# A change to a kernel

A Trainium2 kernel in raw Bass. Each change is traced through the code before it is run; then its result is given, and at the end why.

## The inputs

The reference program's inputs, by name, type and shape:

~~~text
x: float32 [16, 256, 512]
ctx_2048: float32 [16, 256, 512]
mask_BxS2_ik0: int32 [16, 256]
mask_BxS2_bf1: bool [16, 256]
L0_xattn_q_w: float32 [512, 512]
L0_xattn_q_b: float32 [512]
L0_xattn_kv_w: float32 [512, 1024]
L0_xattn_kv_b: float32 [1024]
L0_xattn_out_w: float32 [512, 512]
L0_xattn_out_b: float32 [512]
L0_xattn_postnorm_w: float32 [512]
L0_xattn_mlp_w1: float32 [512, 2048]
L0_xattn_mlp_b1: float32 [2048]
L0_xattn_mlp_w2: float32 [2048, 512]
L0_xattn_mlp_b2: float32 [512]
L1_xattn_Wq: float32 [512, 512]
L1_xattn_Wk: float32 [512, 512]
L1_xattn_Wv: float32 [512, 512]
L1_xattn_Wo: float32 [512, 512]
L1_xattn_ln_gamma: float32 [512]
L1_xattn_ln_beta: float32 [512]
L1_xattn_gate: float32 [1]
~~~

## The kernel

This version passes the check below. Parts that the changes do not touch are left out, as marked.

~~~python
import concourse.bass as bass
from concourse import mybir
from contextlib import ExitStack
F32 = mybir.dt.float32
F32R = mybir.dt.float32r
ALU = mybir.AluOpType
ACT = mybir.ActivationFunctionType
AXIS_X = mybir.AxisListType.X
P = 128
B = 16
S = 256
D = 512
FB = D // P
HEADS = 16
DH = D // HEADS
HG = P // DH
QT = S // P
HIDDEN = 4 * D
MB = HIDDEN // P
SPLIT = 3
MASK_ROW = SPLIT * DH
SHIFT_ROW = MASK_ROW + 1
ROWS_MAX = SHIFT_ROW
ROWS_ALL = SHIFT_ROW + 2
# ... lines 25 to 27 left out
def at_least(eng, sem, value):
    if not (isinstance(value, int) and value <= 0):
        eng.wait_ge(sem, value)
def f32(ap):
    return ap.bitcast(F32)
def product(pe, out, left, right, start, stop):
    (left_h, left_l), (right_h, right_l) = left, right
    pe.matmul(out, left_l, right_h, start=start, stop=False)
    pe.matmul(out, left_h, right_l, start=False, stop=False)
    return pe.matmul(out, left_h, right_h, start=False, stop=stop)
def make_identity(pool, ident, done):
    pool.memset(ident[:, :], 0.0).then_inc(done, 1)
    pool.wait_ge(done, 1)
    pool.affine_select(out=ident[:, :], in_=ident[:, :], compare_op=ALU.not_equal, fill=1.0,
                       base=0, pattern=[[-1, P]], channel_multiplier=1).then_inc(done, 1)
def attention_layer(nc, layer, query_src, key_src, mask_src, weights, vectors, residual_src,
                    mask_rows, result):
    first = layer == 0
    KEYS = 2 * S if first else S
    KB = KEYS // P
    KEY_COL = 0 if first else S
    SCALE = 1.0 / DH if first else DH ** -0.5
    HEADS_PER_STEP = 1 if first else 2
    STEPS = HEADS // HEADS_PER_STEP
# ... lines 52 to 59 stand in the diff
    out_view = None if first else result.rearrange("b (t p) d -> b p t d", p=P)
    ctx = ExitStack()
    with ctx:
        def sb(name, shape, dt=F32):
            return ctx.enter_context(nc.sbuf_tensor(f"l{layer}_{name}", shape, dt))
        def pb(name, shape):
            return ctx.enter_context(nc.psum_tensor(f"l{layer}_{name}", shape, F32))
        def sem(name):
            return ctx.enter_context(nc.semaphore(f"l{layer}_{name}"))
        wq = [sb(f"wq_{p}", [P, FB, D], F32R) for p in "hl"]
        wk = [sb(f"wk_{p}", [P, FB, D], F32R) for p in "hl"]
        wv = [sb(f"wv_{p}", [P, FB, D], F32R) for p in "hl"]
# ... lines 72 to 92 stand in the diff
        if first:
            nT = sb("nT", [P, FB, S])
            squares = nT[:, :, :].rearrange("p (t a) s -> p t (a s)", t=QT)
            bq, bk, bv, post_w = (sb(n, [P, FB]) for n in ("bq", "bk", "bv", "post_w"))
# ... lines 97 to 108 left out
        item_ps = [pb(f"item_ps{n}", [P, D]) for n in range(2)]
        score_ps = pb("score_ps", [P, 4, 512])
        o_ps = [pb(f"o_ps{n}", [P, D]) for n in range(2)]
        ident_made, const_made = sem("ident_made"), sem("const_made")
        raw_loaded = [sem(f"raw_loaded{n}") for n in range(2)]
        w_turned, w_high, w_low = sem("w_turned"), sem("w_high"), sem("w_low")
        vec_loaded, mask_loaded, mask_made, mask_stored = (
            sem(n) for n in ("vec_loaded", "mask_loaded", "mask_made", "mask_stored"))
        setup_step = sem("setup_step")
        tokens_loaded, item_done, high_done, low_done, part_done = (
# ... lines 119 to 132 stand in the diff
            sem(n) for n in ("mean_sq_done", "rstd_step", "rstd_done", "norm_done", "norm_turned",
                             "nT_done", "stored"))
        stage = [probs, tokens]
        def stage_2d(n):
            return stage[n][:, :, :].rearrange("p a b -> p (a b)")
        if first:
# ... lines 139 to 147 left out
            for u, w, scale in ((2, wq, SCALE), (3, wo, 1.0)):
                src = stage_2d(u % 2).rearrange("p (f n) -> p f n", f=FB)
                split_ops.append((u, src, [t[:, :, :] for t in w], scale))
        else:
            raw = [weights[n].rearrange("(f p) n -> p f n", p=P) for n in ("q", "k", "v", "o")]
            split_ops = []
            for u, (w, scale) in enumerate(((wq, SCALE), (wk, 1.0), (wv, 1.0), (wo, 1.0))):
                for f in range(FB):
                    n = FB * u + f
                    split_ops.append((u, item_ps[n % 2][:, :], [t[:, f, :] for t in w], scale))
        last_op_of = [max(n for n, op in enumerate(split_ops) if op[0] == u) for u in range(len(raw))]
# ... lines 159 to 168 stand in the diff
            if first:
                kvb = vectors["kv_b"].rearrange("(f p two) -> p f two", p=P, two=2)
                return [(bq[:, :], column(vectors["q_b"])), (bk[:, :], kvb[:, :, 0]), (bv[:, :], kvb[:, :, 1]),
                        (post_w[:, :], column(vectors["post_w"])),
                        (bo[:, :], vectors["out_b"].partition_broadcast(P))]
# ... lines 174 to 193 stand in the diff
            with nc.allow_non_contiguous_dma(reason="per-feature vectors, once"):
                for dst, src in vectors_to_load():
                    sp.dma_start(dst, src).then_inc(vec_loaded, 16)
# ... lines 197 to 204 left out
                sp.dma_start(raw_view(u), raw[u]).then_inc(raw_loaded[u % 2], 16)
            sp.wait_ge(mask_made, 1)
            sp.dma_start(mask_rows, mask_tile[:, :]).then_inc(mask_stored, 16)
# ... lines 208 to 264 stand in the diff
                    pool.tensor_tensor(stat[:, t, 1:2], stat[:, t, 1:2], eps[:, 0:1], ALU.add).then_inc(rstd_step, 1)
                pool.wait_ge(rstd_step, QT * (b + 1))
                for t in range(QT):
                    n = pool.tensor_tensor(stat[:, t, 2:3], stat[:, t, 1:2], half_power[:, 0:1], ALU.pow)
                n.then_inc(ln_rstd_done, 1)
            def iteration(p, a):
                if first and a is not None:
                    pool.wait_ge(rows_loaded, 16 * (a + 1))
                    for t in range(QT):
                        n = pool.tensor_tensor(rows[:, t, :], rows[:, t, :], bo[:, :], ALU.add)
                    n.then_inc(rows_biased, 1)
                    pool.wait_ge(mean_sq_done, a + 1)
                    pool.tensor_tensor(stat[:, :, 1], stat[:, :, 0], eps[:, :], ALU.add).then_inc(rstd_step, 1)
                    pool.wait_ge(rstd_step, a + 1)
                    for t in range(QT):
                        n = pool.tensor_tensor(stat[:, t, 2:3], stat[:, t, 1:2], half_power[:, 0:1], ALU.pow)
                    n.then_inc(rstd_done, 1)
                if not first and p is not None and not (isinstance(p, int) and p == B - 1):
                    ln_rstd(p + 1)
# ... lines 284 to 293 left out
        def _(act):
            for n, (u, src, (high, _low), scale) in enumerate(split_ops):
# ... lines 296 to 299 left out
                act.activation(high, src, ACT.Copy, scale=scale).then_inc(w_high, 1)
# ... lines 301 to 305 left out
            def high(b, k):
                act.wait_ge(item_done, ITEMS * b + k + 1)
                ps, done = item_ps[k % 2], ITEMS * b + k + 1
                if k < NT:
                    at_least(act, v_done, KB * b)
                    if first:
                        n = act.activation(hT[0][:, k, :], ps[:, :], ACT.Copy)
                    else:
                        act.activation(hT[0][:, k, 0:S], ps[:, 0:S], ACT.Copy)
                        n = act.activation(hT[0][:, k, S:2 * S], ps[:, S:2 * S], ACT.Identity,
# ... lines 316 to 337 stand in the diff
                    act.wait_ge(pv_done, PSTEPS * a + s - 1)
                act.activation(probs[:, s % 2, :].rearrange("p (a b) -> p a b", a=2),
                               score_ps[:, 2 * (s % 2):2 * (s % 2) + 2, :], ACT.Exp).then_inc(probs_ready, 1)
            def o_high(a, g):
                act.wait_ge(o_norm_done, FB * a + g + 1)
                at_least(act, out_done, a)
                if first:
                    n = act.activation(oT[0][:, g, :], o_norm[:, g % 2, :], ACT.Identity, bias=bv[:, g:g + 1])
# ... lines 346 to 371 stand in the diff
            iteration(None, B - 1)
        @block.vector
        def _(dve):
# ... lines 375 to 382 left out
            for n, (u, src, (high, low), scale) in enumerate(split_ops):
                dve.wait_ge(w_high, n + 1)
                dve.scalar_tensor_tensor(low, src, scale, f32(high), ALU.mult, ALU.subtract).then_inc(w_low, 1)
            dve.wait_ge(vec_loaded, 16 * VECTORS)
            if first:
                dve.tensor_scalar(bq[:, :], bq[:, :], SCALE, None, ALU.mult).then_inc(setup_step, 1)
                dve.wait_ge(setup_step, 1)
            else:
# ... lines 391 to 394 left out
                dve.reciprocal(any_inv[:, :], any_key[:, :]).then_inc(part_done, 1)
                dve.wait_ge(part_done, 3)
                dve.wait_ge(setup_step, 1)
                dve.scalar_tensor_tensor(gate_b[:, :], any_key[:, :], tanh_gate[:, 0:1], any_inv[:, :],
                                         ALU.mult, ALU.mult).then_inc(part_done, 1)
# ... lines 400 to 416 left out
            def low(b, k):
                dve.wait_ge(high_done, ITEMS * b + k + 1)
                ps = item_ps[k % 2]
                if k < NT:
                    if first:
                        n = dve.tensor_tensor(hT[1][:, k, :], ps[:, :], f32(hT[0][:, k, :]), ALU.subtract)
                    else:
                        dve.tensor_scalar(aT[:, k % 2, :], ps[:, S:2 * S], gamma[:, k:k + 1], beta[:, k:k + 1],
                                          ALU.mult, ALU.add).then_inc(part_done, 1)
                        dve.tensor_tensor(hT[1][:, k, 0:S], ps[:, 0:S], f32(hT[0][:, k, 0:S]), ALU.subtract)
                        dve.wait_ge(part_done, PARTS0 + NT * b + k + 1)
                        n = dve.tensor_tensor(hT[1][:, k, S:2 * S], aT[:, k % 2, :], f32(hT[0][:, k, S:2 * S]),
                                              ALU.subtract)
# ... lines 430 to 446 stand in the diff
                banks = score_ps[:, 2 * (k % 2):2 * (k % 2) + 2, :]
                if first:
                    out = neg_max[:, :, k]
                else:
                    banks = banks.rearrange("p h (q n) -> p h q n", q=QT)
# ... lines 452 to 468 stand in the diff
                if first:
                    n = dve.scalar_tensor_tensor(oT[1][:, g, :], o_norm[:, g % 2, :], bv[:, g:g + 1],
                                                 f32(oT[0][:, g, :]), ALU.add, ALU.subtract)
                else:
                    n = dve.tensor_tensor(oT[1][:, g, :], o_norm[:, g % 2, :], f32(oT[0][:, g, :]), ALU.subtract)
                n.then_inc(o_low_done, 1)
            def finish(a):
                dve.wait_ge(out_done, a + 1)
                if not first:
# ... lines 478 to 481 left out
                    n.then_inc(rows_done, 1)
# ... lines 483 to 486 left out
                n.then_inc(rows_done, 1)
                dve.wait_ge(rows_done, a + 1)
                at_least(dve, stored, 16 * a)
                for t in range(QT):
                    n = dve.tensor_tensor_reduce(out=squares[:, t, :], in0=rows[:, t, :], in1=rows[:, t, :], scale=1.0 / D,
# ... lines 492 to 514 stand in the diff
                    for g in range(FB):
                        normalise(a, g)
                        o_low(a, g)
# ... lines 518 to 528 stand in the diff
            if not first:
                for n, (u, ps, _parts, _scale) in enumerate(split_ops):
# ... lines 531 to 533 left out
                    f = n % FB
                    for o in range(FB):
# ... lines 536 to 546 stand in the diff
                        if first:
                            pe.wait_ge(tokens_loaded, 32 * (b + 1))
                        else:
                            pe.wait_ge(ln_step, 2 * (b + 1))
                    for t in range(2 * QT):
# ... lines 552 to 560 stand in the diff
                    g = k - NT - NK
                    for f in range(FB):
                        n = product(pe, ps[:, 0:S], [w[:, f, P * g:P * (g + 1)] for w in wq],
# ... lines 564 to 593 stand in the diff
                if first:
# ... lines 595 to 633 stand in the diff
                for t in range(QT):
                    n = product(pe, item_ps[t][:, :], [o[:, g, P * t:P * (t + 1)] for o in oT],
# ... lines 636 to 638 left out
            def turn_norm(a):
                pe.wait_ge(norm_done, a + 1)
                for f in range(FB):
                    for t in range(QT):
# ... lines 643 to 682 stand in the diff
    PAIR = CHUNK // S
    TT = CHUNK // P
# ... lines 685 to 690 left out
    with ctx:
        def sb(name, shape, dt=F32):
            return ctx.enter_context(nc.sbuf_tensor(f"mlp_{name}", shape, dt))
        def sem(name):
            return ctx.enter_context(nc.semaphore(f"mlp_{name}"))
        w1_sb = [sb(f"w1_{p}", [P, FB, HIDDEN], F32R) for p in "hl"]
        w2_sb = [sb(f"w2_{p}", [P, MB, D], F32R) for p in "hl"]
        norm = sb("norm", [P, FB, CHUNK])
        norm_p = [sb(f"norm_{p}", [P, FB, CHUNK], F32R) for p in "hl"]
        hidden = sb("hidden", [P, HBUF, CHUNK])
        hidden_p = [sb(f"hidden_{p}", [P, HBUF, CHUNK], F32R) for p in "hl"]
        rows = sb("rows", [P, TT, D])
# ... lines 703 to 706 left out
        raw_loaded = [sem(f"raw_loaded{n}") for n in range(2)]
        w_high, w_low, vec_loaded = (sem(n) for n in ("w_high", "w_low", "vec_loaded"))
        norm_loaded, norm_high, norm_low = sem("norm_loaded"), sem("norm_high"), sem("norm_low")
        up_done, gelu_done, hidden_low, down_done = (
            sem(n) for n in ("up_done", "gelu_done", "hidden_low", "down_done"))
        rows_loaded, rows_biased, rows_done, stored = (
# ... lines 713 to 760 left out
        def _(act):
# ... lines 762 to 765 left out
            with act.Fori(0, CHUNKS) as c:
# ... lines 767 to 770 left out
                for m in range(MB):
# ... lines 772 to 776 left out
                    act.activation(hidden[:, m % HBUF, :], hidden_ps[m % 4][:, :], ACT.Gelu_apprx_tanh,
                                   bias=b1_col[:, m:m + 1])
                    act.activation(hidden_p[0][:, m % HBUF, :], hidden_ps[m % 4][:, :], ACT.Gelu_apprx_tanh,
                                   bias=b1_col[:, m:m + 1]).then_inc(gelu_done, 1)
# ... lines 781 to 824 left out
def build(nc, t, out):
    nT = nc.dram_tensor("norm_transposed", [B, P, FB, S], F32).ap()
# ... lines 827 to 846 left out
def kernel(**inputs):
# ... lines 848 to 860 left out
    done = run_bass_kernel_spmd(nc, [arrays], core_ids=[0])
    return done.results[0]["out"]
~~~

## The check

Each version is built for the chip and then run in the instruction-level simulator with its race detector on. The run must end, and the outputs must be finite and agree with the reference within bounds. A version can fail by a data race, a semaphore race, a deadlock, NaN or inf, wrong values, a read of memory that it has not written, or a refusal by the build. The simulator fills memory that was never written with NaN and refuses most reads of bytes that still belong to an earlier tile.

## Change 1, to the kernel above

~~~diff
--- before.py
+++ after.py
@@ -52,8 +52,23 @@
     PSTEPS = FB * KB
     NT, NK, NQ = FB, FB, FB
     ITEMS = NT + NK + NQ
-    STACK_DMAS = 2 * SPLIT * HG + 1
     HALF = HEADS // 2
+    HALVES = 2
+    GROUPS = FB // HALVES
+    WIDTH = S + KEYS
+    Q_COLS, K_COLS = slice(0, S), slice(S, WIDTH)
+    Q_HIGH, K_LOW = slice(0, S), slice(S, WIDTH)
+    Q_LOW, K_HIGH = slice(WIDTH, WIDTH + S), slice(WIDTH + S, 2 * WIDTH)
+    STACK_DMAS = HG * 4 + 1
+    INV_ROW = 32
+    SHIFT_ROWS = INV_ROW + HALF
+    NV = KB - 1
+    STEPS_IN_SLOT = [2, 1, 2, 0, 1, 0, 1, 2, 1, 2, 2, 1, 1, 0, 0] if first else [2, 0, 1, 0, 1, 1, 0, 1, 0, 1, 1, 0, 0]
+    TURN_SLOT = [NV + NT + 2, NV + ITEMS - 1] if first else [NV + NT + 1, NV + ITEMS - 1]
+    MAKE_SLOT = [n - 1 for n in TURN_SLOT]
+    NORM_SLOT = 2
+    SLOTS = NV + ITEMS
+    assert len(STEPS_IN_SLOT) == SLOTS and sum(STEPS_IN_SLOT) == STEPS
     x_view = query_src.rearrange("b (t p) d -> b p t d", p=P)
     c_view = key_src.rearrange("b (t p) d -> b p t d", p=P)
     res_view = residual_src.rearrange("b (t p) d -> b p t d", p=P)
@@ -72,21 +87,20 @@
         wo = [sb(f"wo_{p}", [P, FB, D], F32R) for p in "hl"]
         tokens = sb("tokens", [P, 2 * QT, D])
         hT = [sb(f"hT_{p}", [P, FB, 2 * S], F32R) for p in "hl"]
-        kT = [sb(f"kT_{p}", [P, FB, KEYS], F32R) for p in "hl"]
-        qT = [sb(f"qT_{p}", [P, FB, S], F32R) for p in "hl"]
+        qk = sb("qk", [P, FB, 2 * WIDTH], F32R)
         v = sb("v", [P, KB, D])
-        k_stack = sb("k_stack", [ROWS_ALL, HEADS, KEYS], F32R)
-        q_stack = sb("q_stack", [ROWS_ALL, HEADS, S], F32R)
+        stack = sb("stack", [ROWS_ALL, HEADS, WIDTH], F32R)
         probs = sb("probs", [P, 2, HG * S])
         neg_max = sb("neg_max", [P, QT, HEADS])
-        shift = sb("shift", [P, 2, QT, 2 * HALF], F32R)
-        shiftT = sb("shiftT", [2 * HALF, 2, S], F32R)
-        inv_sum = sb("inv_sum", [P, S])
+        row_sum = sb("row_sum", [P, QT, HEADS])
+        shift = sb("shift", [P, HALVES, QT, SHIFT_ROWS])
+        shiftT = sb("shiftT", [SHIFT_ROWS, HALVES, S])
+        inv_sum = sb("inv_sum", [P, FB, S])
+        spread = sb("spread", [SHIFT_ROWS, GROUPS, P])
         o_norm = sb("o_norm", [P, 2, S])
         oT = [sb(f"oT_{p}", [P, FB, S], F32R) for p in "hl"]
         rows = sb("rows", [P, QT, D])
         ident = sb("ident", [P, P])
-        ones = sb("ones", [P, DH])
         half_power = sb("half_power", [P, 1])
         eps = sb("eps", [P, QT])
         stat = sb("stat", [P, QT, 8])
@@ -119,14 +133,14 @@
             sem(n) for n in ("tokens_loaded", "item_done", "high_done", "low_done", "part_done"))
         v_done, v_copied = sem("v_done"), sem("v_copied")
         ln_step, stats_done, ln_rstd_done = sem("ln_step"), sem("stats_done"), sem("ln_rstd_done")
-        stack_loaded = [sem(f"stack_loaded{g}") for g in range(FB)]
-        scores_done, max_done, shift_made, shift_turned, shift_copied = (
-            sem(n) for n in ("scores_done", "max_done", "shift_made", "shift_turned", "shift_copied"))
+        stack_loaded = [sem(f"stack_loaded{h}") for h in range(HALVES)]
+        scores_done, max_done, sum_done, shift_made, shift_turned, shift_copied = (
+            sem(n) for n in ("scores_done", "max_done", "sum_done", "shift_made", "shift_turned", "shift_copied"))
         shift_loaded = [sem(f"shift_loaded{h}") for h in range(2)]
-        shift_step = sem("shift_step")
+        shift_step, spread_done, inv_copied = sem("shift_step"), sem("spread_done"), sem("inv_copied")
         shifted_done, probs_ready, pv_done = sem("shifted_done"), sem("probs_ready"), sem("pv_done")
-        inv_done, o_norm_done, o_high_done, o_low_done = (
-            sem(n) for n in ("inv_done", "o_norm_done", "o_high_done", "o_low_done"))
+        o_norm_done, o_high_done, o_low_done = (
+            sem(n) for n in ("o_norm_done", "o_high_done", "o_low_done"))
         out_done, rows_loaded, rows_biased, rows_done = (
             sem(n) for n in ("out_done", "rows_loaded", "rows_biased", "rows_done"))
         mean_sq_done, rstd_step, rstd_done, norm_done, norm_turned, nT_done, stored = (
@@ -159,10 +173,13 @@
         SPLITS = len(split_ops)
         def raw_view(u):
             return stage_2d(u % 2).rearrange("p (f n) -> p f n", f=raw[u].shape[1])
-        def shift_after(half):
-            return STEPS // 2 * (half + 1) - 1 + 2
-        EARLY = max(STEPS, ITEMS)
-        SHIFT_AT = [min(shift_after(h), EARLY - 1) for h in range(2)]
+        def steps_of(slot):
+            done = sum(STEPS_IN_SLOT[:slot])
+            return range(done, done + STEPS_IN_SLOT[slot])
+        def others_in(slot, p, a):
+            if slot < NV:
+                return ("v", slot + 1) if a is not None else None
+            return ("item", slot - NV) if p is not None else None
         def vectors_to_load():
             def column(vec):
                 return vec.rearrange("(f p) -> p f", p=P)
@@ -174,20 +191,24 @@
             return [(gamma[:, :], column(vectors["gamma"])), (beta[:, :], column(vectors["beta"])),
                     (gate[:, :], vectors["gate"].partition_broadcast(P))]
         VECTORS = 5 if first else 3
+        CONSTS = 6
         def load_tokens(sp, b):
             sp.dma_start(tokens[:, 0:QT, :], x_view[b]).then_inc(tokens_loaded, 16)
             sp.dma_start(tokens[:, QT:2 * QT, :], c_view[b]).then_inc(tokens_loaded, 16)
-        def load_stacks(sp, b, g):
-            heads = slice(HG * g, HG * (g + 1))
-            for slot, (k_part, q_part) in enumerate(((0, 0), (1, 0), (0, 1))):
-                to = slice(DH * slot, DH * (slot + 1))
-                for j in range(HG):
-                    at = slice(DH * j, DH * (j + 1))
-                    sp.dma_start(f32(k_stack[to, HG * g + j, :]), f32(kT[k_part][at, g, :])).then_inc(stack_loaded[g], 16)
-                    sp.dma_start(f32(q_stack[to, HG * g + j, :]), f32(qT[q_part][at, g, :])).then_inc(stack_loaded[g], 16)
-            sp.dma_start(f32(k_stack[MASK_ROW:MASK_ROW + 1, heads, :]),
-                         mask_rows[bass.ds(b, 1), :].rearrange("o (h k) -> o h k", h=1).to_broadcast([1, HG, KEYS])
-                         ).then_inc(stack_loaded[g], 16)
+        def load_stacks(sp, b, half):
+            def move(slot, j, to_cols, src):
+                heads = slice(HALF * half + j, HALF * (half + 1), HG)
+                sp.dma_start(f32(stack[DH * slot:DH * (slot + 1), heads, to_cols]), f32(src)
+                             ).then_inc(stack_loaded[half], 16)
+            for j in range(HG):
+                src = qk[DH * j:DH * (j + 1), GROUPS * half:GROUPS * (half + 1), :]
+                move(0, j, Q_COLS, src[:, :, Q_HIGH])
+                move(0, j, K_COLS, src[:, :, K_HIGH])
+                move(1, j, slice(0, WIDTH), src[:, :, 0:WIDTH])
+                move(2, j, slice(0, WIDTH), src[:, :, WIDTH:2 * WIDTH])
+            sp.dma_start(f32(stack[MASK_ROW:MASK_ROW + 1, HALF * half:HALF * (half + 1), K_COLS]),
+                         mask_rows[bass.ds(b, 1), :].rearrange("o (h k) -> o h k", h=1).to_broadcast([1, HALF, KEYS])
+                         ).then_inc(stack_loaded[half], 16)
         block = ctx.enter_context(nc.Block())
         @block.sync
         def _(sp):
@@ -208,57 +229,64 @@
             sp.wait_ge(w_low, SPLITS)
             load_tokens(sp, 0)
             sp.wait_ge(mask_stored, 16)
-            sp.wait_ge(const_made, 5)
-            def iteration(p, a):
+            sp.wait_ge(const_made, CONSTS)
+            def iteration(p, a, prev):
                 if a is not None:
                     at_least(sp, norm_turned if first else stored, a if first else 16 * a)
                     sp.dma_start(rows[:, :, :], res_view[a]).then_inc(rows_loaded, 16)
+                if first and prev is not None:
+                    sp.wait_ge(nT_done, prev + 1)
+                    sp.dma_start(result[prev], nT[:, :, :]).then_inc(stored, 16)
                 if p is not None and not (isinstance(p, int) and p == B - 1):
                     sp.wait_ge(item_done, ITEMS * p + NT)
                     load_tokens(sp, p + 1)
                 if a is not None:
-                    for half in range(2):
-                        sp.wait_ge(shift_copied, 2 * a + half + 1)
+                    for half in range(HALVES):
+                        sp.wait_ge(shift_copied, HALVES * a + half + 1)
                         for part in range(2):
                             sp.dma_start(
-                                f32(q_stack[SHIFT_ROW + part:SHIFT_ROW + part + 1,
-                                            HALF * half:HALF * (half + 1), :]),
-                                f32(shiftT[HALF * part:HALF * (part + 1), half:half + 1, :]),
+                                f32(stack[SHIFT_ROW + part:SHIFT_ROW + part + 1,
+                                          HALF * half:HALF * (half + 1), Q_COLS]),
+                                shiftT[HALF * part:HALF * (part + 1), half:half + 1, :],
                             ).then_inc(shift_loaded[half], 16)
                 if p is not None:
-                    for g in range(FB):
+                    for half in range(HALVES):
                         if a is None:
-                            sp.wait_ge(low_done, ITEMS * p + NT + NK + g + 1)
+                            sp.wait_ge(low_done, ITEMS * p + NT + NK + GROUPS * (half + 1))
                         else:
-                            sp.wait_ge(shifted_done, PSTEPS * a + KB * (g + 1))
-                        load_stacks(sp, p, g)
-                if a is not None:
-                    if first:
-                        sp.wait_ge(nT_done, a + 1)
-                        sp.dma_start(result[a], nT[:, :, :]).then_inc(stored, 16)
-                    else:
-                        sp.wait_ge(rows_done, a + 1)
-                        sp.dma_start(out_view[a], rows[:, :, :]).then_inc(stored, 16)
-            iteration(0, None)
-            with sp.Fori(1, B - 1) as i:
-                iteration(i, i - 1)
-            iteration(B - 1, B - 2)
-            iteration(None, B - 1)
+                            sp.wait_ge(shifted_done, PSTEPS * a + PSTEPS // HALVES * (half + 1))
+                        load_stacks(sp, p, half)
+                if a is not None and not first:
+                    sp.wait_ge(rows_done, a + 1)
+                    sp.dma_start(out_view[a], rows[:, :, :]).then_inc(stored, 16)
+            iteration(0, None, None)
+            iteration(1, 0, None)
+            with sp.Fori(2, B - 1) as i:
+                iteration(i, i - 1, i - 2)
+            iteration(B - 1, B - 2, B - 3)
+            iteration(None, B - 1, B - 2)
+            if first:
+                sp.wait_ge(nT_done, B)
+                sp.dma_start(result[B - 1], nT[:, :, :]).then_inc(stored, 16)
             sp.wait_ge(stored, 16 * B)
         @block.gpsimd
         def _(pool):
             make_identity(pool, ident, ident_made)
             pool.wait_ge(ident_made, 2)
-            pool.memset(ones[:, :], 1.0).then_inc(const_made, 1)
+            pool.memset(spread[:, :, :], 0.0).then_inc(const_made, 1)
             pool.wait_ge(const_made, 1)
+            pool.affine_select(out=spread[:, :, :].rearrange("p g (j d) -> p g j d", j=HG),
+                               in_=spread[:, :, :].rearrange("p g (j d) -> p g j d", j=HG),
+                               compare_op=ALU.not_equal, fill=1.0, base=-INV_ROW,
+                               pattern=[[-HG, GROUPS], [-1, HG], [0, DH]], channel_multiplier=1).then_inc(const_made, 1)
+            pool.wait_ge(const_made, 2)
+            pool.memset(shift[:, :, :, :], 0.0).then_inc(const_made, 1)
+            pool.wait_ge(const_made, 3)
             pool.memset(half_power[:, :], -0.5).then_inc(const_made, 1)
-            pool.wait_ge(const_made, 2)
+            pool.wait_ge(const_made, 4)
             pool.memset(eps[:, :], RMS_EPS if first else LN_EPS).then_inc(const_made, 1)
-            pool.wait_ge(const_made, 3)
-            pool.memset(f32(k_stack[MASK_ROW:ROWS_ALL, :, :]), 1.0).then_inc(const_made, 1)
-            pool.wait_ge(const_made, 4)
-            pool.memset(f32(q_stack[MASK_ROW:ROWS_ALL, :, :]), 1.0).then_inc(const_made, 1)
             pool.wait_ge(const_made, 5)
+            pool.memset(f32(stack[MASK_ROW:ROWS_ALL, :, :]), 1.0).then_inc(const_made, 1)
             def ln_rstd(b):
                 pool.wait_ge(stats_done, b + 1)
                 for t in range(QT):
@@ -316,22 +344,37 @@
                                            bias=beta[:, k:k + 1], scale=gamma[:, k:k + 1])
                 elif k < NT + NK:
                     g = k - NT
-                    at_least(act, stack_loaded[g], 16 * STACK_DMAS * b)
+                    at_least(act, stack_loaded[g // GROUPS], 16 * STACK_DMAS * b)
                     if first:
-                        n = act.activation(kT[0][:, g, :], ps[:, 0:KEYS], ACT.Identity, bias=bk[:, g:g + 1])
+                        n = act.activation(qk[:, g, K_HIGH], ps[:, 0:KEYS], ACT.Identity, bias=bk[:, g:g + 1])
                     else:
-                        n = act.activation(kT[0][:, g, :], ps[:, 0:KEYS], ACT.Copy)
+                        n = act.activation(qk[:, g, K_HIGH], ps[:, 0:KEYS], ACT.Copy)
                 else:
                     g = k - NT - NK
                     if first:
-                        n = act.activation(qT[0][:, g, :], ps[:, 0:S], ACT.Identity, bias=bq[:, g:g + 1])
+                        n = act.activation(qk[:, g, Q_HIGH], ps[:, 0:S], ACT.Identity, bias=bq[:, g:g + 1])
                     else:
-                        n = act.activation(qT[0][:, g, :], ps[:, 0:S], ACT.Copy)
+                        n = act.activation(qk[:, g, Q_HIGH], ps[:, 0:S], ACT.Copy)
                 n.then_inc(high_done, 1)
+            def step_sum(a, k):
+                act.wait_ge(max_done, STEPS * a + k + 1)
+                for n in range(2):
+                    h = k if first else 2 * k + n
+                    for q in ([n] if first else range(QT)):
+                        bank = score_ps[:, 2 * (k % 2) + n, :]
+                        e = bank if first else bank[:, S * q:S * (q + 1)]
+                        m = act.activation(e, e, ACT.Exp, bias=neg_max[:, q, h:h + 1],
+                                           accum_out=row_sum[:, q, h:h + 1])
+                m.then_inc(sum_done, 1)
             def copy_shift(a, half):
-                act.wait_ge(shift_turned, 2 * a + half + 1)
+                act.wait_ge(shift_turned, HALVES * a + half + 1)
                 at_least(act, shift_loaded[half], 32 * a)
-                act.activation(shiftT[:, half, :], o_ps[half][0:2 * HALF, 0:S], ACT.Copy).then_inc(shift_copied, 1)
+                act.activation(shiftT[:, half, :], o_ps[half][0:SHIFT_ROWS, 0:S], ACT.Copy).then_inc(shift_copied, 1)
+            def copy_inv(a, half):
+                act.wait_ge(spread_done, HALVES * a + half + 1)
+                at_least(act, o_norm_done, FB * a)
+                act.activation(inv_sum[:, GROUPS * half:GROUPS * (half + 1), :].rearrange("p g s -> p (g s)"),
+                               o_ps[half][:, :], ACT.Copy).then_inc(inv_copied, 1)
             def exps(a, s):
                 act.wait_ge(shifted_done, PSTEPS * a + s + 1)
                 if s >= 2:
@@ -346,26 +389,38 @@
                 else:
                     n = act.activation(oT[0][:, g, :], o_norm[:, g % 2, :], ACT.Copy)
                 n.then_inc(o_high_done, 1)
-            def copy_v(p, t):
-                act.wait_ge(v_done, KB * p + t + 1)
-                at_least(act, pv_done, PSTEPS * p)
-                act.activation(v[:, t, :], score_ps[:, t, :], ACT.Copy).then_inc(v_copied, 1)
+            def copy_v(b, t):
+                act.wait_ge(v_done, KB * b + t + 1)
+                at_least(act, pv_done, PSTEPS * b)
+                ps = score_ps[:, 0, :] if t == 0 else item_ps[t % 2][:, :]
+                act.activation(v[:, t, :], ps, ACT.Copy).then_inc(v_copied, 1)
             def iteration(p, a):
-                for k in range(EARLY):
-                    if p is not None and k < ITEMS:
-                        high(p, k)
-                    for half in range(2):
-                        if a is not None and SHIFT_AT[half] == k:
-                            copy_shift(a, half)
+                for slot in range(SLOTS + 1):
+                    before = others_in(slot - 1, p, a) if slot else None
+                    if before is not None:
+                        if before[0] == "v":
+                            copy_v(a, before[1])
+                        else:
+                            high(p, before[1])
+                    if a is not None:
+                        if slot < SLOTS:
+                            for k in steps_of(slot):
+                                step_sum(a, k)
+                        for half in range(HALVES):
+                            if TURN_SLOT[half] == slot - 1:
+                                copy_shift(a, half)
+                            if TURN_SLOT[half] == slot - 2:
+                                copy_inv(a, half)
                 if a is not None:
                     for s in range(PSTEPS):
                         exps(a, s)
+                        if s == 1:
+                            copy_inv(a, 1)
                         if s >= KB and s % KB == 1:
                             o_high(a, s // KB - 1)
                     o_high(a, FB - 1)
                 if p is not None:
-                    for t in range(KB):
-                        copy_v(p, t)
+                    copy_v(p, 0)
             iteration(0, None)
             with act.Fori(1, B) as i:
                 iteration(i, i - 1)
@@ -430,17 +485,17 @@
                 elif k < NT + NK:
                     g = k - NT
                     if first:
-                        n = dve.scalar_tensor_tensor(kT[1][:, g, :], ps[:, 0:KEYS], bk[:, g:g + 1],
-                                                     f32(kT[0][:, g, :]), ALU.add, ALU.subtract)
+                        n = dve.scalar_tensor_tensor(qk[:, g, K_LOW], ps[:, 0:KEYS], bk[:, g:g + 1],
+                                                     f32(qk[:, g, K_HIGH]), ALU.add, ALU.subtract)
                     else:
-                        n = dve.tensor_tensor(kT[1][:, g, :], ps[:, 0:KEYS], f32(kT[0][:, g, :]), ALU.subtract)
+                        n = dve.tensor_tensor(qk[:, g, K_LOW], ps[:, 0:KEYS], f32(qk[:, g, K_HIGH]), ALU.subtract)
                 else:
                     g = k - NT - NK
                     if first:
-                        n = dve.scalar_tensor_tensor(qT[1][:, g, :], ps[:, 0:S], bq[:, g:g + 1],
-                                                     f32(qT[0][:, g, :]), ALU.add, ALU.subtract)
+                        n = dve.scalar_tensor_tensor(qk[:, g, Q_LOW], ps[:, 0:S], bq[:, g:g + 1],
+                                                     f32(qk[:, g, Q_HIGH]), ALU.add, ALU.subtract)
                     else:
-                        n = dve.tensor_tensor(qT[1][:, g, :], ps[:, 0:S], f32(qT[0][:, g, :]), ALU.subtract)
+                        n = dve.tensor_tensor(qk[:, g, Q_LOW], ps[:, 0:S], f32(qk[:, g, Q_HIGH]), ALU.subtract)
                 n.then_inc(low_done, 1)
             def step_max(a, k):
                 dve.wait_ge(scores_done, STEPS * a + k + 1)
@@ -452,17 +507,17 @@
                     out = neg_max[:, :, 2 * k:2 * k + 2].rearrange("p q h -> p h q")
                 dve.tensor_reduce(out, banks, AXIS_X, ALU.max, negate=True).then_inc(max_done, 1)
             def make_shift(a, half):
-                dve.wait_ge(max_done, STEPS * a + STEPS // 2 * (half + 1))
-                src = neg_max[:, :, HALF * half:HALF * (half + 1)]
-                dve.tensor_copy(shift[:, half, :, 0:HALF], src).then_inc(shift_step, 1)
-                dve.wait_ge(shift_step, 2 * a + half + 1)
-                dve.tensor_tensor(shift[:, half, :, HALF:2 * HALF], src, f32(shift[:, half, :, 0:HALF]),
-                                  ALU.subtract).then_inc(shift_made, 1)
+                dve.wait_ge(sum_done, STEPS * a + STEPS // HALVES * (half + 1))
+                heads = slice(HALF * half, HALF * (half + 1))
+                src, high = neg_max[:, :, heads], shift[:, half, :, 0:HALF]
+                dve.tensor_copy(high.bitcast(F32R), src).then_inc(shift_step, 1)
+                dve.reciprocal(shift[:, half, :, INV_ROW:SHIFT_ROWS], row_sum[:, :, heads])
+                dve.wait_ge(shift_step, HALVES * a + half + 1)
+                dve.tensor_tensor(shift[:, half, :, HALF:2 * HALF].bitcast(F32R), src, high, ALU.subtract
+                                  ).then_inc(shift_made, 1)
             def normalise(a, g):
                 dve.wait_ge(pv_done, PSTEPS * a + KB * (g + 1))
-                dve.reciprocal(inv_sum[:, :], o_ps[g % 2][:, S:2 * S]).then_inc(inv_done, 1)
-                dve.wait_ge(inv_done, FB * a + g + 1)
-                dve.tensor_tensor(o_norm[:, g % 2, :], o_ps[g % 2][:, 0:S], inv_sum[:, :], ALU.mult
+                dve.tensor_tensor(o_norm[:, g % 2, :], o_ps[g % 2][:, 0:S], inv_sum[:, g, :], ALU.mult
                                   ).then_inc(o_norm_done, 1)
             def o_low(a, g):
                 dve.wait_ge(o_high_done, FB * a + g + 1)
@@ -492,23 +547,32 @@
                                                  scalar=0.0, op0=ALU.mult, op1=ALU.add,
                                                  accum_out=stat[:, t, 0:1])
                 n.then_inc(mean_sq_done, 1)
-                dve.wait_ge(rstd_done, a + 1)
+            def scale_rows(b):
+                dve.wait_ge(rstd_done, b + 1)
                 for t in range(QT):
                     n = dve.tensor_scalar(rows[:, t, :], rows[:, t, :], stat[:, t, 2:3], None, ALU.mult)
                 n.then_inc(norm_done, 1)
-                dve.wait_ge(norm_turned, a + 1)
+            def weigh_norm(b):
+                dve.wait_ge(norm_turned, b + 1)
                 for f in range(FB):
                     n = dve.tensor_scalar(nT[:, f, :], o_ps[f // 2][:, S * (f % 2):S * (f % 2 + 1)],
                                           post_w[:, f:f + 1], None, ALU.mult)
                 n.then_inc(nT_done, 1)
-            def iteration(p, a):
-                for k in range(EARLY + 1):
-                    if a is not None and k < STEPS:
-                        step_max(a, k)
-                        if (k + 1) % (STEPS // 2) == 0:
-                            make_shift(a, (k + 1) // (STEPS // 2) - 1)
-                    if p is not None and 1 <= k <= ITEMS:
-                        low(p, k - 1)
+            def iteration(p, a, prev):
+                for slot in range(SLOTS + 1):
+                    if a is not None and slot < SLOTS:
+                        for k in steps_of(slot):
+                            step_max(a, k)
+                    if first and prev is not None and slot == 0:
+                        scale_rows(prev)
+                    before = others_in(slot - 1, p, a) if slot else None
+                    if before is not None and before[0] == "item":
+                        low(p, before[1])
+                    if first and prev is not None and slot == NORM_SLOT + 1:
+                        weigh_norm(prev)
+                    for half in range(HALVES):
+                        if a is not None and MAKE_SLOT[half] == slot:
+                            make_shift(a, half)
                 if not first and p is not None and not (isinstance(p, int) and p == B - 1):
                     layer_norm(p + 1)
                 if a is not None:
@@ -518,11 +582,15 @@
                     finish(a)
             if not first:
                 layer_norm(0)
-            iteration(0, None)
-            with dve.Fori(1, B - 1) as i:
-                iteration(i, i - 1)
-            iteration(B - 1, B - 2)
-            iteration(None, B - 1)
+            iteration(0, None, None)
+            iteration(1, 0, None)
+            with dve.Fori(2, B - 1) as i:
+                iteration(i, i - 1, i - 2)
+            iteration(B - 1, B - 2, B - 3)
+            iteration(None, B - 1, B - 2)
+            if first:
+                scale_rows(B - 1)
+                weigh_norm(B - 1)
         @block.tensor
         def _(pe):
             pe.wait_ge(ident_made, 2)
@@ -536,11 +604,12 @@
                         m = pe.transpose(ps[:, P * o:P * (o + 1)], raw_view(u)[:, o, P * f:P * (f + 1)], ident[:, :])
                     m.then_inc(w_turned, 1)
             pe.wait_ge(w_low, SPLITS)
-            pe.wait_ge(const_made, 5)
-            def item(b, k):
+            pe.wait_ge(const_made, CONSTS)
+            def item(b, a, k):
                 ps = item_ps[k % 2]
-                if k < 2:
-                    at_least(pe, rows_done, b - 1)
+                if k < 2 and a is not None:
+                    at_least(pe, rows_done, a)
+                    pe.wait_ge(v_copied, KB * (a + 1) - 1 + k)
                 at_least(pe, low_done, ITEMS * b + k - 1)
                 if k < NT:
                     if k == 0:
@@ -552,9 +621,9 @@
                         n = pe.transpose(ps[:, P * t:P * (t + 1)], tokens[:, t, P * k:P * (k + 1)], ident[:, :])
                 elif k < NT + NK:
                     g = k - NT
-                    if g == 0:
-                        pe.wait_ge(low_done, ITEMS * b + NT)
                     for f in range(FB):
+                        if g == 0:
+                            pe.wait_ge(low_done, ITEMS * b + f + 1)
                         n = product(pe, ps[:, 0:KEYS], [w[:, f, P * g:P * (g + 1)] for w in wk],
                                     [h[:, f, KEY_COL:KEY_COL + KEYS] for h in hT], f == 0, f == FB - 1)
                 else:
@@ -564,30 +633,37 @@
                                     [h[:, f, 0:S] for h in hT], f == 0, f == FB - 1)
                 n.then_inc(item_done, 1)
             def v_item(b, t):
-                at_least(pe, probs_ready, PSTEPS * b)
+                if t == 0:
+                    at_least(pe, probs_ready, PSTEPS * b - 1)
+                elif t <= 2:
+                    pe.wait_ge(low_done, ITEMS * (b + 1))
+                    at_least(pe, rows_done, b)
+                else:
+                    pe.wait_ge(v_copied, KB * b + t - 1)
+                ps = score_ps[:, 0, :] if t == 0 else item_ps[t % 2][:, :]
                 col = KEY_COL + P * t
                 for f in range(FB):
-                    n = product(pe, score_ps[:, t, :], [h[:, f, col:col + P] for h in hT],
+                    n = product(pe, ps, [h[:, f, col:col + P] for h in hT],
                                 [w[:, f, :] for w in wv], f == 0, f == FB - 1)
                 n.then_inc(v_done, 1)
             def scores(a, k):
                 if k < 2:
-                    pe.wait_ge(v_copied, KB * (a + 1))
+                    pe.wait_ge(v_copied, KB * a + 1)
                     at_least(pe, probs_ready, PSTEPS * a)
                 else:
-                    pe.wait_ge(max_done, STEPS * a + k - 1)
+                    pe.wait_ge(sum_done, STEPS * a + k - 1)
                 for n in range(2):
                     h = k if first else 2 * k + n
-                    if h % HG == 0:
-                        pe.wait_ge(stack_loaded[h // HG], 16 * STACK_DMAS * (a + 1))
+                    if h % HALF == 0:
+                        pe.wait_ge(stack_loaded[h // HALF], 16 * STACK_DMAS * (a + 1))
                     out = score_ps[:, 2 * (k % 2) + n, :]
                     if first:
-                        m = pe.matmul(out, q_stack[0:ROWS_MAX, h, P * n:P * (n + 1)], k_stack[0:ROWS_MAX, h, :],
+                        m = pe.matmul(out, stack[0:ROWS_MAX, h, P * n:P * (n + 1)], stack[0:ROWS_MAX, h, K_COLS],
                                       start=True, stop=True)
                     else:
                         for q in range(QT):
-                            m = pe.matmul(out[:, S * q:S * (q + 1)], q_stack[0:ROWS_MAX, h, P * q:P * (q + 1)],
-                                          k_stack[0:ROWS_MAX, h, :], start=True, stop=True)
+                            m = pe.matmul(out[:, S * q:S * (q + 1)], stack[0:ROWS_MAX, h, P * q:P * (q + 1)],
+                                          stack[0:ROWS_MAX, h, K_COLS], start=True, stop=True)
                 m.then_inc(scores_done, 1)
             def turn_shift(a, half):
                 pe.wait_ge(shift_made, 2 * a + half + 1)
@@ -595,39 +671,40 @@
                     at_least(pe, nT_done, a)
                 at_least(pe, o_norm_done, FB * a)
                 for q in range(QT):
-                    n = pe.transpose(o_ps[half][0:2 * HALF, P * q:P * (q + 1)], f32(shift[:, half, q, :]), ident[:, :])
+                    n = pe.transpose(o_ps[half][0:SHIFT_ROWS, P * q:P * (q + 1)], shift[:, half, q, :], ident[:, :])
                 n.then_inc(shift_turned, 1)
+            def spread_sums(a, half):
+                pe.wait_ge(shift_copied, HALVES * a + half + 1)
+                for g in range(GROUPS):
+                    n = pe.matmul(o_ps[half][:, S * g:S * (g + 1)], spread[:, g, :], shiftT[:, half, :],
+                                  start=True, stop=True)
+                n.then_inc(spread_done, 1)
             def shifted(a, s):
                 g, kb = s // KB, s % KB
                 if s % (2 * KB) == 0:
                     pe.wait_ge(shift_loaded[s // (2 * KB)], 32 * (a + 1))
                 if s < 2:
-                    pe.wait_ge(max_done, STEPS * (a + 1) - 1 + s)
+                    pe.wait_ge(sum_done, STEPS * (a + 1) - 1 + s)
                 else:
                     pe.wait_ge(probs_ready, PSTEPS * a + s - 1)
                 for j in range(HG):
                     h = HG * g + j
                     n = pe.matmul(score_ps[:, 2 * (s % 2) + j // 2, S * (j % 2):S * (j % 2 + 1)],
-                                  k_stack[0:ROWS_ALL, h, P * kb:P * (kb + 1)], q_stack[0:ROWS_ALL, h, :],
+                                  stack[0:ROWS_ALL, h, S + P * kb:S + P * (kb + 1)], stack[0:ROWS_ALL, h, Q_COLS],
                                   start=True, stop=True)
                 n.then_inc(shifted_done, 1)
             def weigh(a, s):
                 g, kb = s // KB, s % KB
                 pe.wait_ge(probs_ready, PSTEPS * a + s + 1)
                 if kb == 0 and g < 2:
-                    pe.wait_ge(shift_copied, 2 * a + g + 1)
+                    pe.wait_ge(inv_copied, HALVES * a + g + 1)
                 if kb == 0 and g >= 2:
                     pe.wait_ge(o_norm_done, FB * a + g - 1)
                 for j in range(HG):
                     h, to = HG * g + j, slice(DH * j, DH * (j + 1))
-                    pe.matmul(o_ps[g % 2][to, 0:S], v[:, kb, DH * h:DH * (h + 1)],
-                              probs[:, s % 2, S * j:S * (j + 1)], start=(kb == 0), stop=(kb == KB - 1),
-                              skip_group_check=True, tile_position=(0, DH * j))
-                for j in range(HG):
-                    to = slice(DH * j, DH * (j + 1))
-                    n = pe.matmul(o_ps[g % 2][to, S:2 * S], ones[:, :], probs[:, s % 2, S * j:S * (j + 1)],
-                                  start=False, stop=(kb == KB - 1), skip_group_check=True,
-                                  tile_position=(0, DH * j))
+                    n = pe.matmul(o_ps[g % 2][to, 0:S], v[:, kb, DH * h:DH * (h + 1)],
+                                  probs[:, s % 2, S * j:S * (j + 1)], start=(kb == 0), stop=(kb == KB - 1),
+                                  skip_group_check=True, tile_position=(0, DH * j))
                 n.then_inc(pv_done, 1)
             def project(a, g):
                 pe.wait_ge(o_low_done, FB * a + g + 1)
@@ -643,40 +720,51 @@
                         n = pe.transpose(o_ps[f // 2][:, S * (f % 2) + P * t:S * (f % 2) + P * (t + 1)],
                                          rows[:, t, P * f:P * (f + 1)], ident[:, :])
                 n.then_inc(norm_turned, 1)
-            def iteration(p, a):
-                for k in range(EARLY):
-                    if a is not None and k < STEPS:
-                        scores(a, k)
-                    if p is not None and k < ITEMS:
-                        item(p, k)
-                    for half in range(2):
-                        if a is not None and SHIFT_AT[half] == k:
+            def iteration(p, a, prev):
+                for slot in range(SLOTS):
+                    if a is not None:
+                        for k in steps_of(slot):
+                            scores(a, k)
+                    other = others_in(slot, p, a)
+                    if other is not None:
+                        if other[0] == "v":
+                            v_item(a, other[1])
+                        else:
+                            item(p, a, other[1])
+                    if first and prev is not None and slot == NORM_SLOT:
+                        turn_norm(prev)
+                    for half in range(HALVES):
+                        if a is not None and TURN_SLOT[half] == slot:
                             turn_shift(a, half)
+                        if a is not None and TURN_SLOT[half] == slot - 1:
+                            spread_sums(a, half)
                 if a is not None:
                     if p is not None:
                         pe.wait_ge(low_done, ITEMS * (p + 1))
+                    else:
+                        pe.wait_ge(v_copied, KB * (a + 1))
                     shifted(a, 0)
                     for s in range(PSTEPS):
                         if s + 1 < PSTEPS:
                             shifted(a, s + 1)
+                        if s == PSTEPS - 1 and p is not None:
+                            v_item(p, 0)
                         weigh(a, s)
+                        if s == 0:
+                            spread_sums(a, 1)
                         if s >= KB and s % KB == KB - 1:
                             project(a, s // KB - 1)
-                ahead = KB // 2
-                if p is not None:
-                    for t in range(ahead):
-                        v_item(p, t)
+                elif p is not None:
+                    v_item(p, 0)
                 if a is not None:
                     project(a, FB - 1)
-                if p is not None:
-                    for t in range(ahead, KB):
-                        v_item(p, t)
-                if first and a is not None:
-                    turn_norm(a)
-            iteration(0, None)
-            with pe.Fori(1, B) as i:
-                iteration(i, i - 1)
-            iteration(None, B - 1)
+            iteration(0, None, None)
+            iteration(1, 0, None)
+            with pe.Fori(2, B) as i:
+                iteration(i, i - 1, i - 2)
+            iteration(None, B - 1, B - 2)
+            if first:
+                turn_norm(B - 1)
 def mlp(nc, nT, x, w1, b1, w2, b2, x1):
     CHUNK = 512
     CHUNKS = B * S // CHUNK
~~~

### Trace

1. Hunks in order.
- Constants: `WIDTH`, column slices, `STACK_DMAS = 17`, `SHIFT_ROWS = 40`, slot tables.
- Buffers: `qk` and `stack` merged; new `row_sum`, `spread`; `shift`, `shiftT` become F32; `inv_sum` x4; `ones` removed.
- Semaphores: `stack_loaded` per half; new `sum_done`, `spread_done`, `inv_copied`; `inv_done` removed.
- `steps_of`, `others_in`; `CONSTS = 6`; `load_stacks` per half.
- SP: `nT` store deferred. Pool: `spread`, `shift` memset.
- ACT: `step_sum` in place on `score_ps`, `copy_inv`, `copy_v` from `item_ps`.
- DVE: `low` into `qk`, reciprocal in `make_shift`, `scale_rows`/`weigh_norm` deferred.
- PE: `item`, `v_item`, `scores` waits, `spread_sums`, ones-matmuls removed, new order.

2. Counts. Layer 0: KB=4, NV=3, SLOTS=15; running step totals 2,3,5,5,6,6,7,9,10,12,14,15,16,16,16; TURN=[9,14], MAKE=[8,13]. Layer 1: KB=2, SLOTS=13, total 8, TURN=[6,12], MAKE=[5,11]. Both asserts hold. Pool increments `const_made` six times. `load_stacks` issues 4x4+1=17 DMAs. Is `copy_inv(a,1)` doubled? The slot test needs slot 16, outside `range(16)`; only `s == 1` fires. `spread_sums(a,1)` needs slot 15, outside `range(15)`; only `s == 0` fires. Two increments per batch each.

3. Stack layout. `src[:,:,0:WIDTH]` is Q_HIGH, K_LOW; the upper half is Q_LOW, K_HIGH; slot 0 is high by high. Half 1, j=2 gives heads 10, 14 from groups 2, 3, equal to `HG*g+j`. Rows 96:99 are memset to 1, then the mask fills K columns of row 96 and the shifts fill Q columns of 97, 98. `scores` reads rows 0:97, clear of the shift DMAs. Overwrite of `stack` waits on `shifted_done` 8 and 16 (layer 0), which follow PE's `low_done >= ITEMS*(p+1)`. Rewriting `qk` is held by `at_least(act, stack_loaded[g // GROUPS], ...)`; Q items come later on ACT and `low` waits on `high_done`.

4. `spread`. The select value is p-32-4g-j, so 1 stands at p=32+4g+j. Output partition 32j+d receives `shiftT` row 32+4g+j, the reciprocal sum of head 8*half+4g+j, matching `normalise`'s `inv_sum[:, g, :]`. Columns 16:32 of `shift` are written only by Pool's memset. PE's `const_made >= 6` precedes every score, hence every DVE write and transpose of `shift`.

5. Score banks. `step_sum(k)` waits `max_done >= k+1`, then writes banks 2(k%2), +1. `scores(k)` waits `sum_done >= k-1`, step k-2, the same banks. DVE meanwhile reads the other pair. `shifted(0)` waits 15 (step 14, banks 0,1), `shifted(1)` waits 16. `row_sum` is first written by `accum_out`; `make_shift` waits `sum_done` 8 and 16. Whether `accum_out` overwrites its destination the Trainium skill does not say; the code holds no initial write.

6. The reciprocal in `make_shift` carries no increment. Is the transpose ordered after it? `shift_made` sits on the later DVE `tensor_tensor`, behind a wait on `shift_step`. The Trainium skill, PSUM — Partial Sum Buffer, gives the VectorE queue as strict FIFO and an engine-attached increment as firing on completion. The columns 32:40 are disjoint from what that `tensor_tensor` reads, so the stale same-engine read does not arise. The reciprocal itself carries no increment; the later `shift_made` covers its completion.

7. `o_ps` lifetimes, batch a. `turn_norm(a-1)` at slot 2 waits `norm_done`, raised after `normalise(a-1)` on DVE. `weigh_norm` reads at DVE slot 3; `turn_shift` has `at_least(pe, nT_done, a)`. `spread_sums` waits `shift_copied`; its two `start=True` matmuls share a bank but neither accumulates. `weigh` g=0 waits `inv_copied >= 2a+1`, g=1 waits 2a+2, so `normalise` (through `pv_done`) sees `inv_sum` written, replacing the removed `inv_done` wait. `copy_inv` guards the overwrite with `o_norm_done >= FB*a`.

8. V items. `v_item(p,0)` writes bank 0 after `probs_ready >= 16p-1`, exps 14, banks 0,1; `scores(k<2)` waits `v_copied >= 4a+1`. t=1,2 use `item_ps[1]`, `item_ps[0]` after `low_done` and `rows_done >= b`; t=3 waits `v_copied >= 4b+2`, the t=1 copy. `item` 0 waits 4a+3, `item` 1 waits 4a+4, which also covers `weigh`'s reads of `v`; the last trip waits `KB*(a+1)` directly. Layer 1: item 1 waits 2a+2, the t=1 copy. For p=0, `item(0,11)` has waited `low_done >= 10`, covering `hT`. `high` holds `hT` until `v_done >= KB*b`.

9. Deferred norm. SP reloads `rows` after `norm_turned >= a`, that is `turn_norm(a-1)`, the last reader. `finish(a)` writes `squares` after `stored >= 16a`; store a-1 is issued early in the same trip, one store in flight. Pool's `stat` write follows `rows_loaded`, hence `scale_rows(a-1)`. Stores: prev 0..14 plus 15, total 256.

10. Deadlock, layer 0. PE slot 0 needs stacks and `rows_done` from the previous trip. Slot 2: `scores(4)` needs step 2, ACT slot 1; `turn_norm` needs `scale_rows`, DVE slot 0. Item 0 (slot 3) needs ACT slot 2. `make_shift(0)` at slot 8 needs step 7, ACT slot 7; turn at 9, copy at 10, spread at 10, `copy_inv` at 11. Half 1: steps end at slot 12, make 13, turn 14, copy 15. `copy_inv(a,1)` follows exps 1; `spread_sums(a,1)` follows `weigh(0)`, needing exps 0 only. Layer 1: `make_shift(0)` at 5 needs step 3, slot 4. Every wait points backward.

11. SBUF, layer 0, bytes per partition: weights 65536, tokens 8192, hT 16384, qk 24576, v 8192, stack 49152, probs 8192 = 180224; neg_max 128, row_sum 128, shift 640, shiftT 2048, inv_sum 4096, spread 1024, o_norm 2048, oT 8192, rows 4096, ident 512, small 76, nT 4096, biases 64: total 207372. The Trainium skill, SBUF — State Buffer, gives about 208 KiB usable; about 5,500 bytes remain. `bo` is D wide, 2048. The allocations in lines 97 to 108 are left out, so the total cannot be closed. Growth is 4480 bytes.

12. Values. Sums now come from the first pass (rows 0:97) and probabilities from the second, shifted by high plus low of the same `neg_max`; both carry the mask row, so they agree to rounding. The mask magnitude is not printed.

13. No fault follows from the printed lines. Open risks rank: SBUF space at build, `accum_out` semantics. The riskiest new access is `v_item` reusing `item_ps`, closed by `pe.wait_ge(v_copied, KB * (a + 1) - 1 + k)` and `at_least(pe, rows_done, b)`. The version is expected to pass.

Verdict before the run: it passes the check (chance of passing: 64 in 100).

### Result

The version failed with a data race.

~~~text
RaceCondition: Serialization hazard (Pool instruction with Q7 core 0 writing SBUF partitions 96-111 then Pool instruction with Q7 core 6 writing SBUF partitions 96-111): the earlier instruction is Pool instruction #147 and engine Pool is only synchronized with Pool instructions through #146 when the current instruction issues; two Q7 cores both reading, or both writing, the same 16 SBUF partitions at the same time can corrupt data and hang the Pool engine (seen on trn2 hardware). Make the Pool engine wait for the earlier instruction's completion before it issues the current one.
Earlier instruction:
I-3867 :  PL Memset wait:S[l1_const_made]>=5 out=[dt.float32@l1_stack_set+786432:[[8192, 3], [1, 8192]]] mode=Const constant=1065353216  update:S[l1_const_made]++1
Current instruction:
I-3869 :  PL TensorTensor wait:S[l1_stats_done]>=1 out=[dt.float32@l1_stat_set+1:[[16, 128], [1, 1]]] in=[dt.float32@l1_stat_set+1:[[16, 128], [1, 1]], dt.float32@l1_eps_set:[[2, 128], [1, 1]]] op=AluOpType.add  update:S[l1_rstd_step]++1
~~~

## Trying a fix

The message is about layer 1. Pool memset I-3867 (#147) fills `stack[MASK_ROW:ROWS_ALL, :, :]`, partitions 96 to 98, and raises `const_made` to 6. Cores are counted from the operand's start partition, so core 0 serves 96-111. The next Pool instruction, I-3869 in `ln_rstd`, writes `stat` on 128 partitions, where core 6 serves 96-111. It waits only for `stats_done >= 1`, and Pool is synchronised through #146. Before the change `pool.wait_ge(const_made, 5)` closed the constants; the change moved the stack memset, a sixth increment, behind that wait. A repair can supply Pool's own wait for 6. Directly after the memset it covers whichever Pool instruction comes next, in both layers. The other printed set-up instructions on Pool already have such a wait between them.

~~~diff
--- before.py
+++ after.py
@@ -288,4 +288,5 @@
             pool.wait_ge(const_made, 5)
             pool.memset(f32(stack[MASK_ROW:ROWS_ALL, :, :]), 1.0).then_inc(const_made, 1)
+            pool.wait_ge(const_made, CONSTS)
             def ln_rstd(b):
                 pool.wait_ge(stats_done, b + 1)
~~~

With six increments printed and `CONSTS = 6`, the wait is satisfied by Pool's own memset, so it adds no cycle and no increment, and it orders #147 before any later Pool instruction. Space is unchanged. The remaining risk is a second fault behind this one, in layer 1's score, sum or `item_ps` hand-overs, or in the values. The printed waits there appear to close, so a pass is the likelier outcome. Chance of passing: 84 in 100.

The patched version passed the check.

The run confirms that Pool's wait for `CONSTS` closes the reported hazard and that no second fault hides behind it in the simulator; the patched version was not run on a chip. It cures the fault and keeps the whole change. Pool gives up only starting `ln_rstd` in layer 1 before the `stack` memset ends. In layer 0 the wait adds no needed order, since `rows_loaded` already follows SP's own wait, `sp.wait_ge(const_made, CONSTS)`.

## Why change 1 failed

The deciding rule is the message's: two Q7 cores must not both write, or both read, the same 16 partitions unordered, even in different tensors. The Trainium skill, GPSIMD Engine Reference, agrees that consecutive Pool instructions are no barrier between cores. Before the change Pool's own wait for the last memset gave that order; in layer 1 SP's later wait does not give it, as `load_tokens(sp, 0)` is issued ahead of it. The message reports possible corruption and hangs on trn2.

The trace in hindsight. Step 1 reduced the Pool hunk to "Pool: `spread`, `shift` memset". Step 2 noted "Pool increments `const_made` six times" and step 4 used the count for PE's wait alone; no step compared it with Pool's own waits. No step visited the end of Pool's setup or `ln_rstd`; step 9's "Pool's `stat` write follows `rows_loaded`" holds for layer 0 only.

The wait for 5 is an unchanged context line in the hunk, which made its move from last to second last easy to miss. Step 13's "No fault follows from the printed lines" is therefore false.

The slot counts and the SBUF sum (207372, growth 4480) recount correctly. The `accum_out` use of step 5 also stands in the patched version; its simulator pass does not settle it for the chip.

To carry over. When a change adds, merges or removes instructions in a Pool setup chain, pair every increment with the Pool wait that follows it, the last included, and treat an unchanged wait constant as moved. Then check, for each layer's path, whether the next Pool instruction's wait descends from that last increment, even where the two touch different tensors in the same partitions.
